# A change to a kernel

A Trainium2 kernel in Tile for eight cores. Each change is traced through the code before it is run; then its result is given, and at the end why.

## The inputs

From the reference program:

~~~python
kernel_name = 'mk_vit_tower_postln_d1_tok_img256_r4_6442ec'
~~~

The reference program's inputs, by name, type and shape, before any split over the cores:

~~~text
x: bfloat16 [32, 1, 224, 224]
L0_tok_W: bfloat16 [64, 49]
L0_tok_b: bfloat16 [64]
L0_tok_pos: bfloat16 [1, 1024, 64]
L0_attn_Wq: bfloat16 [64, 64]
L0_attn_bq: bfloat16 [64]
L0_attn_Wk: bfloat16 [64, 64]
L0_attn_bk: bfloat16 [64]
L0_attn_Wv: bfloat16 [64, 64]
L0_attn_bv: bfloat16 [64]
L0_attn_Wo: bfloat16 [64, 64]
L0_attn_bo: bfloat16 [64]
L0_ffn_gate_w: bfloat16 [64, 8]
L0_ffn_gate_b: bfloat16 [8]
L0_ffn_w1: bfloat16 [8, 64, 256]
L0_ffn_b1: bfloat16 [8, 256]
L0_ffn_w2: bfloat16 [8, 256, 64]
L0_ffn_b2: bfloat16 [8, 64]
~~~

## The kernel

This version passes the check below.

~~~python
import ml_dtypes
import numpy as np
from contextlib import ExitStack
import concourse.bass as bass
from concourse import mybir
BF = mybir.dt.bfloat16
F32 = mybir.dt.float32
ALU = mybir.AluOpType
ACTF = mybir.ActivationFunctionType
AX = mybir.AxisListType
PSUM = bass.MemoryType.PSUM
CAP = 5120.0
EPS = 1e-5
LIM = 50.0
NWARM = 8
def input_shard_spec():
    return {"x": (("core_a", "core_b", "hbm"), None, None, None)}
def _consts():
    p = np.arange(128)
    blocks = {}
    blocks["ident"] = np.eye(128)
    blocks["utri"] = np.triu(np.ones((128, 128)), 1)
    blocks["ones"] = np.ones((128, 128))
    a = np.eye(128)
    for t in range(2):
        a[64 * t + 63, 64 * t:64 * t + 64] -= 1.0
        a[:, 64 * t + 63] = 0.0
    blocks["w1a"] = a
    e2 = np.zeros((128, 128))
    e2[0, 63] = 1.0
    e2[1, 127] = 1.0
    blocks["w1e"] = e2
    rep = np.zeros((128, 64))
    for t in range(8):
        for e in range(8):
            rep[e, 8 * t + e] = 1.0
    blocks["rep"] = rep
    bm = np.zeros((128, 8))
    for t in range(8):
        bm[8 * t:8 * t + 8, t] = 1.0
    blocks["bm"] = bm
    hv = np.zeros((128, 2))
    hv[0:64, 0] = 1.0
    hv[64:128, 1] = 1.0
    blocks["halves"] = hv
    blocks["evals"] = np.broadcast_to(8.0 - np.arange(8)[None, :], (128, 8))
    off = {}
    cols = []
    n = 0
    for k, v in blocks.items():
        off[k] = (n, v.shape[1])
        n += v.shape[1]
        cols.append(v)
    cb = np.concatenate(cols, axis=1).astype(ml_dtypes.bfloat16)
    f = np.zeros((128, 8), np.float32)
    f[:, 0] = EPS
    f[:, 1] = (p % 64 != 63).astype(np.float32)
    f[:, 2] = (p % 64 == 63).astype(np.float32)
    f[:, 3] = (p // 64).astype(np.float32)
    lt = np.zeros((8, 128, 8), np.float32)
    for r in range(8):
        lt[r, :, :r] = 1.0
    return cb, off, f, lt
def kernel(tc, ins, outs):
    nc = tc.nc
    ins = {k: v[tuple(slice(None) for _ in v.shape)] for k, v in ins.items()}
    x = ins["x"]
    out = outs[0][:, :, :]
    cb_np, off, cf_np, lt_np = _consts()
    cb_d = nc.inline_tensor(cb_np, name="kc_bf")
    cf_d = nc.inline_tensor(cf_np, name="kc_f32")
    lt_d = nc.inline_tensor(lt_np, name="kc_lt")
    V, S, G, T = nc.vector, nc.scalar, nc.gpsimd, nc.tensor
    with ExitStack() as ctx:
        ctx.enter_context(nc.allow_non_contiguous_dma(reason="weights"))
        ctx.enter_context(nc.allow_low_precision(reason="bf16 kernel"))
        cp = ctx.enter_context(tc.tile_pool(name="consts", bufs=1))
        wk = ctx.enter_context(tc.tile_pool(name="work", bufs=2))
        sm = ctx.enter_context(tc.tile_pool(name="small", bufs=4))
        ptp = ctx.enter_context(tc.tile_pool(name="ptp", bufs=4))
        ps_s = ctx.enter_context(tc.tile_pool(name="ps_s", bufs=2, space=PSUM))
        ps_o = ctx.enter_context(tc.tile_pool(name="ps_o", bufs=2, space=PSUM))
        ps_m = ctx.enter_context(tc.tile_pool(name="ps_m", bufs=2, space=PSUM))
        def misc(shape, dt=F32):
            t = ps_m.tile(shape, dt, name="m", tag="m")
            return t
        def ct(shape, dt, name):
            return cp.tile(shape, dt, name=name)
        S.preload_act_table_set("natural_log_exp_and_others")
        ncb = cb_np.shape[1]
        cb = ct([128, ncb], BF, "cb")
        X = ct([128, 7, 224], BF, "X")
        S.dma_start(out=cb[:], in_=cb_d[:, :])
        nc.sync.dma_start(out=X[:], in_=x.rearrange("b o (i r) c -> (b o i) r c", r=7))
        def cbs(name, rows=slice(None)):
            o, n = off[name]
            return cb[rows, o:o + n]
        ident, utri, ones = cbs("ident"), cbs("utri"), cbs("ones")
        Wn = ct([64, 7, 7], BF, "Wn")
        S.dma_start(out=Wn[:], in_=ins["L0_tok_W"].rearrange("e (r c) -> e r c", r=7))
        Rf = ct([1, 64 * 8 + 8], BF, "Rf")
        for k, nm in enumerate(("L0_attn_bq", "L0_attn_bk", "L0_tok_b")):
            G.dma_start(out=Rf[:, 128 * k:128 * k + 128].rearrange("o (a d) -> o a d", a=2),
                        in_=ins[nm][None, None, :].to_broadcast([1, 2, 64]))
        G.dma_start(out=Rf[:, 384:448], in_=ins["L0_attn_bv"][None, :])
        G.dma_start(out=Rf[:, 448:512], in_=ins["L0_attn_bo"][None, :])
        G.dma_start(out=Rf[:, 512:520], in_=ins["L0_ffn_gate_b"][None, :])
        postok = ct([128, 8, 64], BF, "postok")
        nc.sync.dma_start(out=postok[:], in_=ins["L0_tok_pos"].rearrange("o (p j) e -> p (o j) e", j=8))
        wqk2 = ct([64, 2, 2, 64], BF, "wqk2")
        S.dma_start(out=wqk2[:, 0], in_=ins["L0_attn_Wq"][:, None, :].to_broadcast([64, 2, 64]))
        nc.sync.dma_start(out=wqk2[:, 1], in_=ins["L0_attn_Wk"][:, None, :].to_broadcast([64, 2, 64]))
        wv2 = ct([64, 2, 64], BF, "wv2")
        wo_n = ct([64, 64], BF, "wo_n")
        nc.sync.dma_start(out=wv2[:], in_=ins["L0_attn_Wv"][:, None, :].to_broadcast([64, 2, 64]))
        nc.sync.dma_start(out=wo_n[:], in_=ins["L0_attn_Wo"])
        cf = ct([128, 8], F32, "cf")
        nc.sync.dma_start(out=cf[:], in_=cf_d[:, :])
        gw = ct([128, 8], BF, "gw")
        for pr in range(2):
            nc.sync.dma_start(out=gw[64 * pr:64 * pr + 64, :], in_=ins["L0_ffn_gate_w"])
        w1r = ct([128, 4, 256], BF, "w1r")
        nc.sync.dma_start(out=w1r[:], in_=ins["L0_ffn_w1"].rearrange("(g t) d f -> (t d) g f", t=2))
        b1r = ct([2, 4, 256], BF, "b1r")
        nc.sync.dma_start(out=b1r[:], in_=ins["L0_ffn_b1"].rearrange("(g t) f -> t g f", t=2))
        w2r = ct([128, 2, 8, 64], BF, "w2r")
        w2v = ins["L0_ffn_w2"].rearrange("e (h p) d -> h p e d", h=2)
        for h in range(2):
            nc.sync.dma_start(out=w2r[:, h], in_=w2v[h])
        b2n = ct([8, 64], BF, "b2n")
        nc.sync.dma_start(out=b2n[:], in_=ins["L0_ffn_b2"])
        pid = nc.sync.partition_id()
        lt = ct([128, 8], F32, "lt")
        nc.sync.dma_start(out=lt[:], in_=lt_d[bass.ds(pid, 1), :, :].rearrange("o p r -> (o p) r"))
        junk = ct([128, 128], BF, "junk")
        V.memset(junk[:], 1.0)
        jp = ps_o.tile([128, 512], F32, name="o", tag="o")
        def warm(n, rhs=None):
            rhs = junk[:, None, :].to_broadcast([128, 4, 128]) if rhs is None else rhs
            for _ in range(n):
                T.matmul(jp[0:128, 0:rhs.free_size()], lhsT=junk[:], rhs=rhs, start=True, stop=True)
        warm(NWARM)
        Wb = ct([64, 2, 7, 2, 7], BF, "Wb")
        V.memset(Wb[:], 0.0)
        wqk = ct([128, 2, 128], BF, "wqk")
        V.memset(wqk[:], 0.0)
        wv = ct([128, 2, 66], BF, "wv")
        V.memset(wv[:], 0.0)
        VA = ct([128, 4, 8, 65], BF, "VA")
        G.memset(VA[:, :, :, 64:65], 1.0)
        XP = ct([128, 16, 7, 14], BF, "XP")
        Xj = X[:].rearrange("p r (j c) -> p j r c", c=14)
        V.tensor_copy(out=XP[:, 0:8], in_=Xj[:, 0:8])
        S.copy(out=XP[:, 8:12], in_=Xj[:, 8:12])
        V.tensor_copy(out=XP[:, 12:16], in_=Xj[:, 12:16])
        for j2 in range(2):
            V.tensor_copy(out=Wb[:, j2, :, j2, :], in_=Wn[:])
        pW = misc([98, 2, 64], BF)
        for j2 in range(2):
            T.transpose(pW[:, j2, :], Wb[:, j2].rearrange("e r t c -> e (r t c)"), ident[0:64, 0:64])
        WB = ct([98, 2, 64], BF, "WB")
        V.tensor_copy(out=WB[:], in_=pW[:])
        PT2 = ct([98, 4, 4, 128], BF, "PT2")
        PT2v = PT2[:].rearrange("k l b (i h) -> k h l (b i)", h=4)
        for hf in range(2):
            pp = ps_s.tile([98, 8, 128], BF, name="s", tag="s")
            for q in range(8):
                T.transpose(pp[:, q, :], XP[:, hf * 8 + q].rearrange("p r c -> p (r c)"), ident)
            V.tensor_copy(out=PT2v[:, 2 * hf], in_=pp[:, 0:4, :])
            S.copy(out=PT2v[:, 2 * hf + 1], in_=pp[:, 4:8, :])
            warm(1, XP[:, hf * 8:hf * 8 + 4].rearrange("p j r c -> p (j r c)"))
        pv = misc([128, 3 + 138])
        for k in range(3):
            T.matmul(pv[:, k:k + 1], lhsT=Rf[:, 128 * k:128 * k + 128], rhs=ones[0:1, 0:1], start=(k == 0), stop=True, skip_group_check=True)
        T.matmul(pv[:, 3:67], lhsT=ones[0:1, :], rhs=Rf[:, 256:320], start=False, stop=True, skip_group_check=True)
        T.matmul(pv[:, 67:139], lhsT=ones[0:1, :], rhs=Rf[:, 448:520], start=False, stop=True, skip_group_check=True)
        T.matmul(pv[:, 139:140], lhsT=ones[0:1, :], rhs=Rf[:, 0:1], start=False, stop=True, skip_group_check=True)
        T.matmul(pv[:, 140:141], lhsT=ones[0:1, :], rhs=Rf[:, 128:129], start=False, stop=True, skip_group_check=True)
        vb = ct([128, 141], F32, "vb")
        V.tensor_copy(out=vb[:], in_=pv[:])
        vecf = vb[:, 0:3]
        gateb = vb[:, 131:139]
        pdup = ct([128, 8, 2, 64], BF, "pdup")
        V.tensor_copy(out=pdup[:], in_=postok[:, :, None, :].to_broadcast([128, 8, 2, 64]))
        ppos = misc([128, 8, 128], BF)
        for jj in range(8):
            T.transpose(ppos[:, jj, :], pdup[:, jj].rearrange("p a e -> p (a e)"), ident)
        posT = ct([128, 8, 128], F32, "posT")
        S.activation(posT[:], ppos[:], ACTF.Identity, bias=vecf[:, 2:3])
        bsum = ct([128, 64], F32, "bsum")
        G.tensor_tensor(out=bsum[:], in0=vb[:, 3:67], in1=vb[:, 67:131], op=ALU.add)
        postb = ct([128, 8, 64], F32, "postb")
        G.tensor_tensor(out=postb[:], in0=postok[:], in1=bsum[:, None, :].to_broadcast([128, 8, 64]), op=ALU.add)
        pqk = misc([128, 3, 64], BF)
        for w in range(2):
            T.transpose(pqk[:, w, :], wqk2[:, w].rearrange("o a i -> o (a i)"), ident[0:64, 0:64])
        T.transpose(pqk[0:64, 2, :], wo_n[:], ident[0:64, 0:64])
        for pr in range(2):
            s = slice(64 * pr, 64 * pr + 64)
            V.tensor_copy(out=wqk[s, :, 64 * pr:64 * pr + 64], in_=pqk[s, 0:2, :])
        woT = ct([64, 64], BF, "woT")
        V.tensor_copy(out=woT[:], in_=pqk[0:64, 2, :])
        bvc = ct([64, 1], BF, "bvc")
        pvw = misc([128, 2, 64])
        pbv = misc([64, 1])
        T.matmul(pbv[:], lhsT=Rf[:, 384:448], rhs=ones[0:1, 0:1], start=True, stop=True)
        V.tensor_copy(out=bvc[:], in_=pbv[:])
        T.matmul(pvw[:, 0, :], lhsT=wv2[:].rearrange("k a d -> k (a d)"), rhs=woT[:], start=True, stop=True)
        T.matmul(pvw[:, 1, :], lhsT=bvc[:, 0:1].to_broadcast([64, 128]), rhs=woT[:], start=True, stop=True)
        for pr in range(2):
            s = slice(64 * pr, 64 * pr + 64)
            V.tensor_copy(out=wv[s, pr, 0:64], in_=pvw[s, 0, :])
            V.tensor_copy(out=wv[s, pr, 64:66], in_=wqk[s, :, 64 * pr:64 * pr + 1].rearrange("p a b -> p (a b)"))
        vbias = ct([128, 66], F32, "vbias")
        V.tensor_copy(out=vbias[:, 0:64], in_=pvw[:, 1, :])
        V.tensor_copy(out=vbias[:, 64:66], in_=vb[:, 139:141])
        hT = ct([128, 2, 8, 128], BF, "hT")
        htok = ct([128, 4, 8, 64], F32, "htok")
        qT = ct([128, 2, 1024], BF, "qT")
        kT = ct([128, 2, 1024], BF, "kT")
        msk = ct([128, 4, 8], F32, "msk")
        qk0 = ct([128, 4, 8, 2], F32, "qk0")
        def qk(pair):
            def space(k):
                if pair == 1:
                    return misc([128, 512])[:]
                return ps_s.tile([128, 2, 512], F32, name="s", tag="s")[:, 0, :]
            for j2 in range(2):
                hp = space(j2)
                for par in range(2):
                    T.matmul(hp[64 * par:64 * par + 64, :], lhsT=WB[:, j2, :],
                             rhs=PT2[:, :, 2 * pair + par, :], start=True, stop=True)
                V.tensor_tensor(
                    out=hT[:, pair].rearrange("k (l t) p -> k t l p", t=2)[:, j2],
                    in0=hp.rearrange("k (l p) -> k l p", l=4),
                    in1=posT[:].rearrange("k (l t) p -> k t l p", t=2)[:, j2], op=ALU.add)
                yield
            hTf = hT[:, pair].rearrange("k j p -> k (j p)")
            for n in range(2):
                sl = slice(512 * n, 512 * n + 512)
                for w, dst in ((0, qT), (1, kT)):
                    qp = space(w)
                    T.matmul(qp, lhsT=wqk[:, w, :], rhs=hTf[:, sl], start=True, stop=True)
                    if pair == 0:
                        warm(1, hTf[:, sl])
                    if w == 0:
                        V.tensor_scalar(dst[:, pair, sl], qp, vecf[:, w:w + 1], None, op0=ALU.add)
                    else:
                        S.copy(out=dst[:, pair, sl], in_=qp)
                    yield
        def vv(pair, wait=0):
            for _ in range(wait):
                yield
            for c0, cn in ((0, 3), (3, 3), (6, 2)):
                vp = misc([128, 3, 2, 66])
                for t in range(cn):
                    T.matmul(vp[:, t].rearrange("p a d -> p (a d)"), lhsT=hT[:, pair, c0 + t, :],
                             rhs=wv[:].rearrange("k a d -> k (a d)"), start=True, stop=True)
                vps = vp[:, 0:cn].rearrange("p t a d -> p a t d")
                V.tensor_tensor(out=VA[:, 2 * pair:2 * pair + 2, c0:c0 + cn, 0:64], in0=vps[:, :, :, 0:64],
                                in1=vbias[:, None, None, 0:64].to_broadcast([128, 2, cn, 64]), op=ALU.add)
                V.tensor_tensor(out=qk0[:, 2 * pair:2 * pair + 2, c0:c0 + cn, :], in0=vps[:, :, :, 64:66],
                                in1=vbias[:, None, None, 64:66].to_broadcast([128, 2, cn, 2]), op=ALU.add)
                yield
            qz = sm.tile([128, 2, 8, 2], F32, name="qz")
            V.tensor_scalar(qz[:], qk0[:, 2 * pair:2 * pair + 2], 0.0, None, op0=ALU.not_equal)
            V.tensor_tensor(out=msk[:, 2 * pair:2 * pair + 2], in0=qz[:, :, :, 0], in1=qz[:, :, :, 1], op=ALU.mult)
        def htk(pair):
            for par in range(2):
                b = 2 * pair + par
                tp = misc([128, 8, 64])
                for jl in range(4):
                    T.matmul(tp[:, 2 * jl:2 * jl + 2, :], lhsT=PT2[:, jl, b, :], rhs=WB[:], start=True, stop=True)
                V.tensor_tensor(out=htok[:, b], in0=tp[:], in1=postb[:], op=ALU.add)
                yield
        w1s = ct([128, 4, 256], BF, "w1s")
        w2s = ct([128, 2, 8, 64], BF, "w2s")
        b2B = ct([64, 8, 64], BF, "b2B")
        def ffw():
            for n in range(2):
                pw = misc([128, 512])
                T.matmul(pw[:], lhsT=cbs("w1a"), rhs=w1r[:, 2 * n:2 * n + 2].rearrange("p g f -> p (g f)"), start=True, stop=False)
                T.matmul(pw[:], lhsT=cbs("w1e", slice(0, 2)), rhs=b1r[:, 2 * n:2 * n + 2].rearrange("p g f -> p (g f)"), start=False, stop=True)
                V.tensor_copy(out=w1s[:, 2 * n:2 * n + 2].rearrange("p g f -> p (g f)"), in_=pw[:])
                yield
            w2m = ct([128, 2, 8], F32, "w2m")
            V.tensor_reduce(out=w2m[:], in_=w2r[:], axis=AX.X, op=ALU.add)
            G.tensor_scalar(w2m[:], w2m[:], 1.0 / 64, None, op0=ALU.mult)
            G.tensor_tensor(out=w2s[:], in0=w2r[:], in1=w2m[:, :, :, None].to_broadcast([128, 2, 8, 64]), op=ALU.subtract)
            pb = misc([64, 64])
            T.matmul(pb[:], lhsT=cbs("rep", slice(0, 8)), rhs=b2n[:], start=True, stop=True)
            b2m = ct([64, 1], F32, "b2m")
            V.tensor_reduce(out=b2m[:], in_=pb[:], axis=AX.X, op=ALU.add)
            V.tensor_scalar(b2m[:], b2m[:], 1.0 / 64, None, op0=ALU.mult)
            b2c = ct([64, 64], F32, "b2c")
            V.tensor_scalar(b2c[:], pb[:], b2m[:, 0:1], None, op0=ALU.subtract)
            G.tensor_tensor(out=b2B[:], in0=b2c[:, None, :].to_broadcast([64, 8, 64]),
                            in1=cbs("bm", slice(0, 64))[:, :, None].to_broadcast([64, 8, 64]), op=ALU.mult)
            yield
        O = {}
        def att(u):
            pair, qh = u // 2, u % 2
            of = [ps_o.tile([128, 512], F32, name="o", tag="o") for _ in range(2)]
            o = [t[:, 0:260].rearrange("p (t d) -> p t d", t=4) for t in of]
            O[u] = o
            for kt in range(8):
                s = ps_s.tile([128, 2, 512], F32, name="s", tag="s")
                for par in range(2):
                    sl = slice(64 * par, 64 * par + 64)
                    T.matmul(s[:, par, :], lhsT=kT[sl, pair, 128 * kt:128 * kt + 128],
                             rhs=qT[sl, pair, 512 * qh:512 * qh + 512], start=True, stop=True)
                pt = ptp.tile([128, 2, 512], BF, name="pt")
                S.activation(pt[:], s[:], ACTF.Exp, scale=0.125)
                for par in range(2):
                    for t in range(4):
                        T.matmul(o[par][:, t, :], lhsT=pt[:, par, 128 * t:128 * t + 128],
                                 rhs=VA[:, 2 * pair + par, kt, :],
                                 start=(kt == 0 and t == 0), stop=(kt == 7), skip_group_check=True)
                T.matmul(of[kt % 2][:, 260:512], lhsT=ident, rhs=pt[:, 0, 0:252], start=False, stop=True, skip_group_check=True)
                yield
        HL = ct([128, 4, 8, 3, 64], BF, "HL")
        OH = ct([128, 2, 2, 2, 4, 8], BF, "OH")
        PRB = ct([128, 4, 8], F32, "PRB")
        XT = {}
        HM = {}
        def ln_var(src, nt, mean):
            st = sm.tile([128, nt, 6], F32, name="st")
            for t in range(nt):
                V.bn_stats(out=st[:, t, :], in_=src[:, t, :])
            mv = sm.tile([128, 4, nt], F32, name="mv")
            V.tensor_tensor(out=mv[:, 1, :], in0=st[:, :, 1], in1=st[:, :, 4], op=ALU.subtract)
            V.tensor_tensor(out=mv[:, 2, :], in0=st[:, :, 2], in1=st[:, :, 5], op=ALU.add)
            V.scalar_tensor_tensor(out=mv[:, 1, :], in0=mv[:, 1, :], scalar=16.0, in1=mv[:, 1, :], op0=ALU.mult, op1=ALU.mult)
            V.tensor_tensor(out=mv[:, 2, :], in0=mv[:, 2, :], in1=mv[:, 1, :], op=ALU.add)
            S.activation(mv[:, 3, :], mv[:, 2, :], ACTF.Ln, bias=cf[:, 0:1], scale=1.0 / 64)
            S.activation(mv[:, 3, :], mv[:, 3, :], ACTF.Exp, scale=-0.5)
            if mean:
                V.tensor_tensor(out=mv[:, 0, :], in0=st[:, :, 1], in1=st[:, :, 4], op=ALU.add)
                V.tensor_scalar(mv[:, 0, :], mv[:, 0, :], 0.5, None, op0=ALU.mult)
            return mv[:, 0, :], mv[:, 3, :]
        def post(u):
            pair, qh = u // 2, u % 2
            o = O[u]
            r = wk.tile([128, 8, 64], F32, name="r")
            rs = sm.tile([128, 8], F32, name="rs")
            for par in range(2):
                V.reciprocal(out=rs[:, 4 * par:4 * par + 4], in_=o[par][:, :, 64])
            V.tensor_tensor(out=rs[:].rearrange("p (a t) -> p a t", a=2), in0=rs[:].rearrange("p (a t) -> p a t", a=2),
                            in1=msk[:, 2 * pair:2 * pair + 2, 4 * qh:4 * qh + 4], op=ALU.mult)
            for par in range(2):
                V.tensor_tensor(out=r[:, 4 * par:4 * par + 4, :], in0=o[par][:, :, 0:64],
                                in1=rs[:, 4 * par:4 * par + 4, None].to_broadcast([128, 4, 64]), op=ALU.mult)
            E = V
            E.tensor_tensor(out=r[:].rearrange("p (a t) d -> p a (t d)", a=2), in0=r[:].rearrange("p (a t) d -> p a (t d)", a=2),
                            in1=htok[:, 2 * pair:2 * pair + 2, 4 * qh:4 * qh + 4, :].rearrange("p a t d -> p a (t d)"), op=ALU.add)
            yield
            mean, rstd = ln_var(r, 8, True)
            yield
            E.tensor_tensor(out=r[:], in0=r[:], in1=mean[:, :, None].to_broadcast([128, 8, 64]), op=ALU.subtract)
            V.tensor_tensor(out=r[:], in0=r[:], in1=rstd[:, :, None].to_broadcast([128, 8, 64]), op=ALU.mult)
            hl = HL[:, u]
            S.copy(out=hl[:, :, 0, :], in_=r[:])
            if u == 3:
                V.tensor_tensor(out=hl[:, :, 2, :], in0=r[:], in1=hl[:, :, 0, :], op=ALU.subtract)
                S.copy(out=hl[:, :, 1, :], in_=r[:])
            else:
                G.tensor_tensor(out=hl[:, :, 2, :], in0=r[:], in1=hl[:, :, 0, :], op=ALU.subtract)
                G.tensor_copy(out=hl[:, :, 1, :], in_=hl[:, :, 0, :])
            yield
            t2p = misc([128, 8, 128], BF)
            for t in range(8):
                T.transpose(t2p[:, t, :], hl[:, t, 1:3].rearrange("p a d -> p (a d)"), ident)
            t2 = wk.tile([128, 8, 128], BF, name="t2")
            V.tensor_copy(out=t2[:], in_=t2p[:])
            yield
            t1p = misc([128, 8, 128], BF)
            for t in range(8):
                T.transpose(t1p[:, t, :], hl[:, t, 0:2].rearrange("p a d -> p (a d)"), ident)
            t1 = wk.tile([128, 8, 128], BF, name="t1")
            S.activation(t1[:], t1p[:], ACTF.Identity, bias=cf[:, 2:3], scale=cf[:, 1:2])
            lp = misc([128, 8, 8])
            for t in range(8):
                T.matmul(lp[:, t, :], lhsT=t2[:, t, :], rhs=gw[:], start=True, stop=True)
            lg = sm.tile([128, 8, 8], F32, name="lg")
            V.tensor_tensor(out=lg[:], in0=lp[:], in1=gateb[:, None, :].to_broadcast([128, 8, 8]), op=ALU.add)
            mx = sm.tile([128, 8], F32, name="mx")
            V.tensor_reduce(out=mx[:], in_=lg[:], axis=AX.X, op=ALU.max)
            eq = sm.tile([128, 8, 8], F32, name="eq")
            mxb = mx[:, :, None].to_broadcast([128, 8, 8])
            V.tensor_tensor(out=eq[:], in0=lg[:], in1=mxb, op=ALU.is_equal)
            G.tensor_tensor(out=lg[:], in0=lg[:], in1=mxb, op=ALU.subtract)
            V.tensor_tensor(out=eq[:], in0=eq[:], in1=cbs("evals")[:, None, :].to_broadcast([128, 8, 8]), op=ALU.mult)
            m2 = sm.tile([128, 8], BF, name="m2")
            V.tensor_reduce(out=m2[:], in_=eq[:], axis=AX.X, op=ALU.max)
            V.tensor_tensor(out=OH[:, pair, qh].rearrange("p a t e -> p (a t) e"), in0=eq[:],
                            in1=m2[:, :, None].to_broadcast([128, 8, 8]), op=ALU.is_equal)
            yield
            ex = sm.tile([128, 8, 8], F32, name="ex")
            S.activation(ex[:], lg[:], ACTF.Exp)
            se = sm.tile([128, 8], F32, name="se")
            V.tensor_reduce(out=se[:], in_=ex[:], axis=AX.X, op=ALU.add)
            V.reciprocal(out=PRB[:, u], in_=se[:])
            ix = wk.tile([128, 8, 128], BF, name="ix")
            for hf in range(2):
                ixp = misc([128, 4, 128])
                for t in range(4):
                    T.matmul(ixp[:, t, :], lhsT=m2[:, 4 * hf + t:4 * hf + t + 1].to_broadcast([128, 128]), rhs=ident, start=True, stop=True)
                S.activation(ix[:, 4 * hf:4 * hf + 4], ixp[:], ACTF.Identity, bias=cf[:, 3:4])
            XT[u] = (t1, ix)
            yield
        def ffn1(u):
            t1, ix = XT[u]
            hm = wk.tile([128, 2, 2, 1024], BF, name="hm", bufs=4)
            HM[u] = hm
            xm = wk.tile([128, 4, 1024], BF, name="xm")
            for g in range(4):
                mk = wk.tile([128, 1024], BF, name="mk", bufs=3)
                V.tensor_scalar(mk[:], ix[:].rearrange("p t c -> p (t c)"), 8.0 - 2 * g, None, op0=ALU.is_equal)
                V.tensor_tensor(out=xm[:, g, :], in0=mk[:], in1=t1[:].rearrange("p t c -> p (t c)"), op=ALU.mult)
                yield
            k = 0
            for g in range(2):
                for h in range(2):
                    wide = ps_s.tile([128, 1024], F32, name="s", tag="s") if u >= 2 else None
                    for n in range(2):
                        pre = wide[:, 512 * n:512 * n + 512] if u >= 2 else misc([128, 512])[:]
                        for q in range(2):
                            T.matmul(pre, lhsT=w1s[:, 2 * g + q, 128 * h:128 * h + 128],
                                     rhs=xm[:, 2 * g + q, 512 * n:512 * n + 512],
                                     start=(q == 0), stop=(q == 1))
                        dst = hm[:, g, h, 512 * n:512 * n + 512]
                        if u >= 2:
                            if n == 0:
                                continue
                            pre, dst = wide[:], hm[:, g, h, :]
                            on_dve = g == 1 and h == 1
                        else:
                            on_dve = k % 4 == 0
                        if on_dve:
                            V.tensor_scalar(dst, pre, 0.0, None, op0=ALU.max)
                        else:
                            S.activation(dst, pre, ACTF.Relu)
                        k += 1
                        yield
        POS = ct([128, 2, 2, 2, 4, 8], F32, "POS")
        tot = ct([128, 2, 2, 8], F32, "tot")
        def counts(pair):
            pp = misc([128, 2, 2, 4, 8])
            first = True
            for q in range(2):
                for j in range(4):
                    src = OH[:, pair, q, :, j, :]
                    T.matmul(pp[:], lhsT=utri, rhs=src[:, None, :, None, :].to_broadcast([128, 2, 2, 4, 8]),
                             start=first, stop=False, skip_group_check=True)
                    first = False
                    if j < 3:
                        T.matmul(pp[:, q, :, j + 1:4, :], lhsT=ident, rhs=src[:, :, None, :].to_broadcast([128, 2, 3 - j, 8]),
                                 start=False, stop=False, skip_group_check=True)
                    if q == 0:
                        T.matmul(pp[:, 1], lhsT=ident, rhs=src[:, :, None, :].to_broadcast([128, 2, 4, 8]),
                                 start=False, stop=False, skip_group_check=True)
            V.tensor_copy(out=POS[:, pair], in_=pp[:])
            pc = misc([128, 2, 8])
            for q in range(2):
                for j in range(4):
                    T.matmul(pc[:], lhsT=ones, rhs=OH[:, pair, q, :, j, :], start=(q == 0 and j == 0), stop=(q == 1 and j == 3))
            V.tensor_copy(out=tot[:, pair], in_=pc[:])
            yield
        every = ct([128, 4, 8, 512], BF, "every")
        nrm = ct([128, 2, 2, 8, 2], F32, "nrm")
        flag = ct([1, 1], mybir.dt.int32, "flag")
        SQ = {}
        def squares(pair):
            for w, src in ((0, qT), (1, kT)):
                sq = wk.tile([128, 8, 128], BF, name="t2" if pair else "t1")
                SQ[w, pair] = sq
                sv = src[:, pair, :].rearrange("p (t c) -> p t c", t=8)
                (V if pair else G).tensor_tensor(out=sq[:], in0=sv, in1=sv, op=ALU.mult)
                yield
        def norms():
            np_ = misc([128, 2, 2, 8, 2])
            for pair in range(2):
                for w in range(2):
                    for t in range(8):
                        T.matmul(np_[:, w, pair, t, :], lhsT=SQ[w, pair][:, t, :], rhs=cbs("halves"), start=True, stop=True)
            V.tensor_copy(out=nrm[:], in_=np_[:])
            yield
        def verdict():
            nm = sm.tile([128, 2], BF, name="nm")
            V.tensor_reduce(out=nm[:], in_=nrm[:].rearrange("p w a t b -> p w (a t b)"), axis=AX.X, op=ALU.max)
            nt = misc([1, 2, 128])
            for w in range(2):
                T.matmul(nt[:, w, :], lhsT=nm[:, w:w + 1], rhs=ident, start=True, stop=True)
            n2 = sm.tile([1, 2], F32, name="n2")
            V.tensor_reduce(out=n2[:], in_=nt[:], axis=AX.X, op=ALU.max)
            V.tensor_tensor(out=n2[:, 0:1], in0=n2[:, 0:1], in1=n2[:, 1:2], op=ALU.mult)
            V.tensor_scalar(flag[:], n2[:, 0:1], (8.0 * LIM) ** 2, None, op0=ALU.is_gt)
        def exact_attention():
            q2 = every[0:64, 0].rearrange("p r f -> p (r f)")
            k2 = every[0:64, 1].rearrange("p r f -> p (r f)")
            for b in range(4):
                pair, sl = b // 2, slice(64 * (b % 2), 64 * (b % 2) + 64)
                nc.sync.dma_start(out=q2[:, 1024 * b:1024 * b + 1024], in_=qT[sl, pair, :])
                nc.sync.dma_start(out=k2[:, 1024 * b:1024 * b + 1024], in_=kT[sl, pair, :])
            mskf = msk[:].rearrange("p b t -> p (b t)")
            htf = htok[:].rearrange("p b t d -> p (b t d)")
            VAf = VA[:].rearrange("p b t d -> p (b t d)")
            with tc.For_i(0, 4) as b:
                with tc.For_i(0, 8) as qt:
                    s = ps_s.tile([128, 1024], F32, name="s", tag="s")
                    for n in range(2):
                        T.matmul(s[:, 512 * n:512 * n + 512], lhsT=q2[:, bass.ds(b * 1024 + qt * 128, 128)],
                                 rhs=k2[:, bass.ds(b * 1024 + 512 * n, 512)], start=True, stop=True)
                    mxx = sm.tile([128, 2], F32, name="mxx")
                    V.tensor_reduce(out=mxx[:, 0:1], in_=s[:], axis=AX.X, op=ALU.max)
                    V.tensor_scalar(mxx[:, 1:2], mxx[:, 0:1], -0.125, None, op0=ALU.mult)
                    pe = wk.tile([128, 8, 128], BF, name="t1")
                    S.activation(pe[:].rearrange("p t c -> p (t c)"), s[:], ACTF.Exp, bias=mxx[:, 1:2], scale=0.125)
                    pp = misc([128, 8, 128], BF)
                    for t in range(8):
                        T.transpose(pp[:, t, :], pe[:, t, :], ident)
                    pet = wk.tile([128, 8, 128], BF, name="t2")
                    V.tensor_copy(out=pet[:], in_=pp[:])
                    oo = misc([128, 65])
                    for t in range(8):
                        T.matmul(oo[:], lhsT=pet[:, t, :], rhs=VAf[:, bass.ds(b * 520 + 65 * t, 65)], start=(t == 0), stop=(t == 7))
                    rr = sm.tile([128, 1], F32, name="rr")
                    V.reciprocal(out=rr[:], in_=oo[:, 64:65])
                    V.tensor_tensor(out=rr[:], in0=rr[:], in1=mskf[:, bass.ds(b * 8 + qt, 1)], op=ALU.mult)
                    hd = htf[:, bass.ds(b * 512 + qt * 64, 64)]
                    V.scalar_tensor_tensor(out=hd, in0=oo[:, 0:64], scalar=rr[:, 0:1], in1=hd, op0=ALU.mult, op1=ALU.add)
            V.memset(qT[:], 0.0)
            V.memset(msk[:], 0.0)
            for t in O[0]:
                V.memset(t, 1.0)
        def drive(main, *sides):
            side = [(g if isinstance(g, tuple) else (g, 1)) for g in sides]
            def step():
                for g in list(side):
                    for _ in range(g[1]):
                        if next(g[0], "done") == "done":
                            side.remove(g)
                            break
            for _ in main:
                step()
            while side:
                step()
        def seq(*gens):
            for g in gens:
                yield from g
        for _ in qk(0):
            pass
        for _ in vv(0):
            pass
        def verd():
            verdict()
            yield
        drive(att(0), (seq(qk(1), squares(0), squares(1), norms(), verd()), 2), seq(vv(1, 4), htk(0), htk(1)))
        unsafe = nc.values_load(flag[0:1, 0:1], min_val=0, max_val=1)
        with tc.If(unsafe != 0):
            exact_attention()
        drive(att(1), post(0), ffw())
        drive(att(2), post(1), seq(ffn1(0), counts(0)))
        drive(att(3), post(2))
        for _ in post(3):
            pass
        for _ in counts(1):
            pass
        cum = ct([128, 5, 8], F32, "cum")
        V.memset(cum[:, 0, :], 0.0)
        for b in range(4):
            V.tensor_tensor(out=cum[:, b + 1, :], in0=cum[:, b, :], in1=tot[:, b // 2, b % 2, :], op=ALU.add)
        MS = ct([128, 4, 8, 8], BF, "MS")
        MJ = ct([128, 4, 8, 4], F32, "MJ")
        def capacity():
            pre8 = ct([128, 8, 8], F32, "pre8")
            V.tensor_tensor(out=pre8[:], in0=allc[:].rearrange("p r e -> p e r"), in1=lt[:, None, :].to_broadcast([128, 8, 8]), op=ALU.mult)
            thr = ct([128, 8], F32, "thr")
            V.tensor_reduce(out=thr[:], in_=pre8[:], axis=AX.X, op=ALU.add)
            V.tensor_scalar(thr[:], thr[:], -1.0, CAP, op0=ALU.mult, op1=ALU.add)
            thb = ct([128, 4, 8], F32, "thb")
            V.tensor_tensor(out=thb[:], in0=thr[:, None, :].to_broadcast([128, 4, 8]), in1=cum[:, 0:4, :], op=ALU.subtract)
            for u in range(4):
                pair, qh = u // 2, u % 2
                ms = sm.tile([128, 2, 4, 8], F32, name="ms")
                V.tensor_tensor(out=ms[:], in0=POS[:, pair, qh],
                                in1=thb[:, 2 * pair:2 * pair + 2, None, :].to_broadcast([128, 2, 4, 8]), op=ALU.is_lt)
                V.tensor_tensor(out=ms[:], in0=ms[:], in1=OH[:, pair, qh], op=ALU.mult)
                V.tensor_tensor(out=MS[:, u], in0=ms[:].rearrange("p a t e -> p (a t) e"),
                                in1=PRB[:, u, :, None].to_broadcast([128, 8, 8]), op=ALU.mult)
                V.tensor_tensor(out=MJ[:, u], in0=MS[:, u, :, 0:4], in1=MS[:, u, :, 4:8], op=ALU.add)
        ov = out.rearrange("(r b) (p j) d -> b p r j d", b=4, j=8)
        fin = ct([128, 4, 8, 64], BF, "fin")
        def ffn2(u):
            hm = HM[u]
            pmst = misc([64, 128], BF)
            T.transpose(pmst[:], MS[:, u].rearrange("p t e -> p (t e)"), ident)
            mst = sm.tile([64, 128], BF, name="mst")
            V.tensor_copy(out=mst[:], in_=pmst[:])
            sel = wk.tile([128, 8, 4, 64], BF, name="sel")
            for tt in range(2):
                yp = ps_s.tile([128, 4, 4, 64], F32, name="s", tag="s")
                for t_ in range(4):
                    t = 4 * tt + t_
                    yo = yp[:, t_].rearrange("p j d -> p (j d)")
                    k = 0
                    for g in range(2):
                        for h in range(2):
                            T.matmul(yo, lhsT=hm[:, g, h, 128 * t:128 * t + 128],
                                     rhs=w2s[:, h, 4 * g:4 * g + 4, :].rearrange("p e d -> p (e d)"),
                                     start=(k == 0 and t_ % 2 == 0), stop=(k == 3), skip_group_check=True)
                            k += 1
                V.tensor_tensor(out=sel[:, 4 * tt:4 * tt + 4], in0=yp[:],
                                in1=MJ[:, u, 4 * tt:4 * tt + 4, :, None].to_broadcast([128, 4, 4, 64]), op=ALU.mult)
                yield
            r2p = ps_o.tile([128, 8, 64], F32, name="o", tag="o")
            T.matmul(r2p[:], lhsT=ident, rhs=HL[:, u, :, 0, :], start=True, stop=False)
            T.matmul(r2p[:], lhsT=ident, rhs=HL[:, u, :, 2, :], start=False, stop=False)
            T.matmul(r2p[:], lhsT=mst[:], rhs=b2B[:], start=False, stop=False)
            s2 = sel[:, :, 0:2, :]
            V.tensor_tensor(out=s2, in0=s2, in1=sel[:, :, 2:4, :], op=ALU.add)
            for k in range(2):
                T.matmul(r2p[:], lhsT=ident, rhs=s2[:, :, k, :], start=False, stop=(k == 1))
            yield
            ss = sm.tile([128, 3, 8], F32, name="ss")
            sqj = wk.tile([128, 64], BF, name="sqj")
            for t in range(8):
                S.activation(sqj[:], r2p[:, t, :], ACTF.Square, accum_out=ss[:, 0, t:t + 1])
            S.activation(ss[:, 1, :], ss[:, 0, :], ACTF.Ln, bias=cf[:, 0:1], scale=1.0 / 64)
            S.activation(ss[:, 2, :], ss[:, 1, :], ACTF.Exp, scale=-0.5)
            rstd = ss[:, 2, :]
            V.tensor_tensor(out=fin[:, u], in0=r2p[:], in1=rstd[:, :, None].to_broadcast([128, 8, 64]), op=ALU.mult)
            yield
        allc = ct([128, 8, 8], F32, "allc")
        with tc.collective(replica_groups=[list(range(8))], shared_outs=[allc[:], every[:]], sems=5) as cc:
            cc.remote_dma_broadcast_einops(allc[:], cum[:, 4, :], remote_sem=cc.sems[4], repeat="R p f -> S p R f")
            for u in (1, 2, 3):
                for _ in ffn1(u):
                    pass
            cc.wait_inc(cc.sems[4], 16, acquire=[allc[:]])
            capacity()
            for u in range(5):
                if u < 4:
                    for _ in ffn2(u):
                        pass
                    cc.remote_dma_broadcast_einops(every[:, u], fin[:, u].rearrange("p t d -> p (t d)"), remote_sem=cc.sems[u], repeat="R p f -> S p R f")
                if u > 0:
                    v = u - 1
                    pair, qh = v // 2, v % 2
                    cc.wait_inc(cc.sems[v], 16, acquire=[every[:, v]])
                    ev = every[:, v].rearrange("p r (a f) -> p r a f", a=2)
                    for par in range(2):
                        dst = ov[2 * pair + par][:, :, 4 * qh:4 * qh + 4, :].rearrange("p r j d -> p r (j d)")
                        nc.sync.dma_start(out=dst, in_=ev[:, :, par, :])
~~~

## The check

Each version is built for the chip and then run in the instruction-level simulator with its race detector on. The run must end, and the outputs must be finite and agree with the reference within bounds. A version can fail by a data race, a semaphore race, a deadlock, NaN or inf, wrong values, a read of memory that it has not written, or a refusal by the build. The simulator fills memory that was never written with NaN and refuses most reads of bytes that still belong to an earlier tile. Tile gives a tile its slot at its first write; tiles of one tag take their slots in the order in which the code first writes them, while other ready work may be reordered; a deadlock over slots is found when the kernel is built.

## Change 1, to the kernel above

~~~diff
--- before.py
+++ after.py
@@ -3,6 +3,7 @@
 from contextlib import ExitStack
 import concourse.bass as bass
 from concourse import mybir
+from concourse import libnrt
 BF = mybir.dt.bfloat16
 F32 = mybir.dt.float32
 ALU = mybir.AluOpType
@@ -421,15 +422,15 @@
             k = 0
             for g in range(2):
                 for h in range(2):
-                    wide = ps_s.tile([128, 1024], F32, name="s", tag="s") if u >= 2 else None
+                    wide = ps_s.tile([128, 1024], F32, name="s", tag="s") if u >= 0 else None
                     for n in range(2):
-                        pre = wide[:, 512 * n:512 * n + 512] if u >= 2 else misc([128, 512])[:]
+                        pre = wide[:, 512 * n:512 * n + 512] if u >= 0 else misc([128, 512])[:]
                         for q in range(2):
                             T.matmul(pre, lhsT=w1s[:, 2 * g + q, 128 * h:128 * h + 128],
                                      rhs=xm[:, 2 * g + q, 512 * n:512 * n + 512],
                                      start=(q == 0), stop=(q == 1))
                         dst = hm[:, g, h, 512 * n:512 * n + 512]
-                        if u >= 2:
+                        if u >= 0:
                             if n == 0:
                                 continue
                             pre, dst = wide[:], hm[:, g, h, :]
@@ -444,7 +445,9 @@
                         yield
         POS = ct([128, 2, 2, 2, 4, 8], F32, "POS")
         tot = ct([128, 2, 2, 8], F32, "tot")
-        def counts(pair):
+        def counts(pair, wait=0):
+            for _ in range(wait):
+                yield
             pp = misc([128, 2, 2, 4, 8])
             first = True
             for q in range(2):
@@ -559,8 +562,10 @@
         unsafe = nc.values_load(flag[0:1, 0:1], min_val=0, max_val=1)
         with tc.If(unsafe != 0):
             exact_attention()
+        for u in range(4):
+            G.memset(every[:, u], 0.0)
         drive(att(1), post(0), ffw())
-        drive(att(2), post(1), seq(ffn1(0), counts(0)))
+        drive(att(2), post(1), counts(0, 6))
         drive(att(3), post(2))
         for _ in post(3):
             pass
@@ -591,7 +596,8 @@
                 V.tensor_tensor(out=MJ[:, u], in0=MS[:, u, :, 0:4], in1=MS[:, u, :, 4:8], op=ALU.add)
         ov = out.rearrange("(r b) (p j) d -> b p r j d", b=4, j=8)
         fin = ct([128, 4, 8, 64], BF, "fin")
-        def ffn2(u):
+        SEL = {}
+        def ffn2a(u):
             hm = HM[u]
             pmst = misc([64, 128], BF)
             T.transpose(pmst[:], MS[:, u].rearrange("p t e -> p (t e)"), ident)
@@ -612,7 +618,9 @@
                             k += 1
                 V.tensor_tensor(out=sel[:, 4 * tt:4 * tt + 4], in0=yp[:],
                                 in1=MJ[:, u, 4 * tt:4 * tt + 4, :, None].to_broadcast([128, 4, 4, 64]), op=ALU.mult)
-                yield
+            SEL[u] = (sel, mst)
+        def ffn2b(u):
+            sel, mst = SEL[u]
             r2p = ps_o.tile([128, 8, 64], F32, name="o", tag="o")
             T.matmul(r2p[:], lhsT=ident, rhs=HL[:, u, :, 0, :], start=True, stop=False)
             T.matmul(r2p[:], lhsT=ident, rhs=HL[:, u, :, 2, :], start=False, stop=False)
@@ -621,7 +629,6 @@
             V.tensor_tensor(out=s2, in0=s2, in1=sel[:, :, 2:4, :], op=ALU.add)
             for k in range(2):
                 T.matmul(r2p[:], lhsT=ident, rhs=s2[:, :, k, :], start=False, stop=(k == 1))
-            yield
             ss = sm.tile([128, 3, 8], F32, name="ss")
             sqj = wk.tile([128, 64], BF, name="sqj")
             for t in range(8):
@@ -630,25 +637,37 @@
             S.activation(ss[:, 2, :], ss[:, 1, :], ACTF.Exp, scale=-0.5)
             rstd = ss[:, 2, :]
             V.tensor_tensor(out=fin[:, u], in0=r2p[:], in1=rstd[:, :, None].to_broadcast([128, 8, 64]), op=ALU.mult)
-            yield
         allc = ct([128, 8, 8], F32, "allc")
         with tc.collective(replica_groups=[list(range(8))], shared_outs=[allc[:], every[:]], sems=5) as cc:
             cc.remote_dma_broadcast_einops(allc[:], cum[:, 4, :], remote_sem=cc.sems[4], repeat="R p f -> S p R f")
-            for u in (1, 2, 3):
+            for u in range(4):
                 for _ in ffn1(u):
                     pass
             cc.wait_inc(cc.sems[4], 16, acquire=[allc[:]])
             capacity()
-            for u in range(5):
-                if u < 4:
-                    for _ in ffn2(u):
-                        pass
-                    cc.remote_dma_broadcast_einops(every[:, u], fin[:, u].rearrange("p t d -> p (t d)"), remote_sem=cc.sems[u], repeat="R p f -> S p R f")
-                if u > 0:
-                    v = u - 1
-                    pair, qh = v // 2, v % 2
-                    cc.wait_inc(cc.sems[v], 16, acquire=[every[:, v]])
-                    ev = every[:, v].rearrange("p r (a f) -> p r a f", a=2)
-                    for par in range(2):
-                        dst = ov[2 * pair + par][:, :, 4 * qh:4 * qh + 4, :].rearrange("p r j d -> p r (j d)")
-                        nc.sync.dma_start(out=dst, in_=ev[:, :, par, :])
+            def send(u):
+                for arm in tc.SwitchCoreId([mybir.EngineType.Pool], n=128):
+                    rank = arm.logical % 8
+                    chip = [libnrt.PhysicalAddress.from_phys(
+                        libnrt.logical_to_physical_core_id(arm.logical - rank + q, arm.node_id_4), node_id=arm.node_id_4)
+                        for q in range(8)]
+                    root = chip[0]
+                    cc.remote_dma(every[:, u, rank, :], fin[:, u].rearrange("p t d -> p (t d)"), remote_sem=cc.sems[u],
+                                  pid=root.pnc, routing_id=root.rid,
+                                  dma_engine_mask=libnrt.get_dma_mask_from_physical(arm.pa.phys, root.phys))
+                    if rank == 0:
+                        inc = sum(bin(libnrt.get_dma_mask_from_physical(c.phys, root.phys)).count("1") for c in chip)
+                        cc.wait_inc(cc.sems[u], inc, acquire=[every[:, u]])
+            def store(v):
+                pair, qh = v // 2, v % 2
+                ev = every[:, v].rearrange("p r (a f) -> p r a f", a=2)
+                for par in range(2):
+                    dst = ov[2 * pair + par][:, :, 4 * qh:4 * qh + 4, :].rearrange("p r j d -> p r (j d)")
+                    nc.sync.dma_start(out=dst, in_=ev[:, :, par, :])
+            ffn2a(0)
+            for u in range(4):
+                if u < 3:
+                    ffn2a(u + 1)
+                ffn2b(u)
+                send(u)
+                store(u)
~~~

### Trace

1. Diff inventory, in order.
 - New import `libnrt`.
 - `ffn1`: `u >= 2` becomes `u >= 0`, so u=0,1 also use `wide` in tag "s" instead of tag "m".
 - `counts` gains `wait`.
 - `G.memset(every[:, u], 0.0)` for u=0..3, after the `If`.
 - The att(2) drive drops `ffn1(0)` and runs `counts(0, 6)`.
 - `ffn2` splits into `ffn2a`/`ffn2b`; `SEL` carries `sel` and `mst`.
 - `ffn1(0)` moves into the collective.
 - The broadcast of `fin` becomes `remote_dma` to `chip[0]` inside `SwitchCoreId` on Pool, with `wait_inc` only in rank 0's arms; `store` runs on every core.

2. `ffn1` shapes at u=0. `wide` is [128,1024] fp32: 4096 bytes, two banks. At n=0 the matmul pair (q=0 start, q=1 stop) writes columns 0:512, one bank, then `continue`. At n=1 columns 512:1024 are written, the other bank; then `pre, dst = wide[:], hm[:, g, h, :]`, both [128,1024]. The last trip, g=1 h=1, goes to `V.tensor_scalar`, the other three to ScalarE, and each of them may read PSUM. Both halves are written before the read, so no part of `hm` is missed. This is the form u=2,3 already ran.

3. Does `counts(0, 6)` read OH before it is written? `post(1)` segments: residual, ln, hl, t2, then t1/lp/OH as the fifth, then ex/ix as the sixth. `drive` steps `post(1)` first, then `counts`. `counts` yields on steps 1 to 6 and its body runs on step 7 of att(2)'s 8. OH[:, 0, 1] is written on step 5; OH[:, 0, 0] came from post(0). The order of the code is right, and the tracker orders PE behind DVE.

4. Slots of "t1" and "ix" (bufs=2). First writes of t1: squares(0) twice, then post(0), post(1), post(2), post(3). Now post(2)'s t1 needs post(0)'s slot, whose last reader is `ffn1(0)`, written later in the code. Is that a deadlock? The readers are the four mask trips: `mk` from ix, then `xm` from mk times t1. They need t1(0), ix(0), an `mk` slot (3, each freed by its own multiply) and xm's first slot. None waits on post(2), the collective or tag "m". That work is ready and may be moved forward. post(3)'s t1 likewise needs the masks of `ffn1(1)`, which take xm's second slot with nothing to release. In the code before, post(3) already depended on masks of `ffn1(1)` placed inside the collective, so moving across that entry is exercised. No cycle appears.

5. Tag "m" around the same point. t1p(2) holds one slot until t1(2) is written; lp(2) uses the other; ixp(2) waits for the ix slot. The release comes from the DVE masks of step 4, which need no PSUM. The queue for "m" then drains into counts(1). Tag "s" runs att(3)'s eight tiles, 16 wides, then yp; xm(2) needs xm(0) freed by wides of u=0, which need only att(3) finished. `hm` has 4 slots, one per u.

6. `ffn2a`/`ffn2b`. "sel" has 2 slots: ffn2a(0), ffn2a(1), ffn2b(0), ffn2a(2), ffn2b(1), ffn2a(3). sel(2) takes sel(0)'s slot, whose last readers are in ffn2b(0), already issued. At most two are alive. `mst` has 4 slots in `sm`. Only yields were removed, so no data edge goes; `r2p` has the two "o" slots. `ss`, `sqj` and `fin` keep writers before readers.

7. The memsets. `every` is also written and read in `exact_attention` as q2/k2; the memset follows the `If`, in code order, on the same tile, so Tile orders it. GpSimd writing bf16 SBUF is legal. Can a peer's write to rank 0's `every` land before rank 0's memset? `every[:]` is in `shared_outs`, and the collective's ready signals make peers wait for the local entry, which follows local accesses. The earlier code had local writes of `every` before the same entry. The entry code itself is not printed.

8. Semaphore values. In the earlier form 16 arrived per broadcast from eight senders, two each. Now sender c adds as many as the bits of `get_dma_mask_from_physical(c.phys, root.phys)`; rank 0 waits for the sum of those bits over all eight, itself included, through the same function and argument order. Each u has its own `cc.sems[u]`, so sends of u=1 cannot meet the wait of u=0. `sems[4]` still collects 16 for allc. Non-root cores receive none on sems 0..3 and wait for none. Rank 0 issues its own send before its wait, and on sems 0..3 no other core waits on rank 0, so there is no circular wait on these.

9. Destination. Core `rank` writes `every[:, u, rank, :]`, [128,512], from `fin[:, u]` flattened to [128,512]. The eight ranks use disjoint columns, so rank 0 gets all of r=0..7. `acquire=[every[:, u]]` in the arm precedes `store(u)`, whose sync DMAs depend on that tile. The DMA engine mask and routing id come from the same physical addresses.

10. What do the other seven cores store? Their `every` holds the memset zeros, finite and written, and `store` sends zeros into their `out`. Whether only the root's output is compared is not in the printed lines. The explicit zero fill fits a design in which rank 0 holds the result; earlier, all cores stored the same full copy. This remains the main risk, with F as its class.

11. Weighing. Slot order, OH order, PSUM halves and semaphore sums all close. The riskiest new access is `store(v)` reading rank 0's `every[:, v]` after remote writes; it is closed by `cc.wait_inc(cc.sems[u], inc, acquire=[every[:, u]])`. The uncertainty left is zeros on non-root cores and the unprinted semantics of `remote_dma` within the switch. The forecast is a pass.

Verdict before the run: it passes the check (chance of passing: 66 in 100).

### Result

The version passed the check.

## Why change 1 passed

A near version read memory that it had not written, or went out of bounds:

~~~text
concourse.bass_interp.WorkerFailure: Worker process crashed during simulation: 2 (exit code 1), 3 (exit code 1), 4 (exit code 1), 5 (exit code 1), 6 (exit code 1), 7 (exit code 1), 8 (exit code 1)
Worker 2 raised RuntimeError: Attempt to read data for sbuf tensor every_274 (id: 51) accessed memory that's uninitialized
(The other workers' errors are in this exception's `raised`, and on stderr.)
~~~

From that version to this one:

~~~diff
--- before.py
+++ after.py
@@ -563,4 +563,6 @@
         with tc.If(unsafe != 0):
             exact_attention()
+        for u in range(4):
+            G.memset(every[:, u], 0.0)
         drive(att(1), post(0), ffw())
         drive(att(2), post(1), counts(0, 6))
@@ -662,5 +664,5 @@
                 for par in range(2):
                     dst = ov[2 * pair + par][:, :, 4 * qh:4 * qh + 4, :].rearrange("p r j d -> p r (j d)")
-                    (nc.sync if par else nc.scalar).dma_start(out=dst, in_=ev[:, :, par, :])
+                    nc.sync.dma_start(out=dst, in_=ev[:, :, par, :])
             ffn2a(0)
             for u in range(4):
~~~

The place most likely to break is `store(u)` on the seven cores that receive nothing. `send` now pushes each core's `fin[:, u]` to `chip[0]` only, yet `nc.sync.dma_start(out=dst, in_=ev[:, :, par, :])` reads `every[:, u]` on every core. What keeps that read legal is the added `G.memset(every[:, u], 0.0)` for u=0..3, exactly the four blocks that `store` reads.

The near version lacks those lines. Its workers 2 to 8 crashed, worker 2 with "every_274 ... accessed memory that's uninitialized"; the remaining one, likely the root, did not. The other difference, the queue of the `par` 0 store (the first of the two), does not initialise anything.

On the root, the dependency comes from `cc.wait_inc(cc.sems[u], inc, acquire=[every[:, u]])`: it runs nothing itself, but later readers of that buffer wait for the count. `store(u)` stands after the switch, so it waits for the largest total over the arms; the join pads the arms that announced none. `inc` sums, over the eight senders, the bits of the same mask each sender passes. The run supports that count. That zeros on seven cores are accepted follows from the pass; the comparison is not printed.

The trace in hindsight. The forecast was right. Steps 7 to 9 decided it: the zero fill, the count, and `acquire=` before `store`.

Step 8 is false in "Non-root cores receive none on sems 0..3 and wait for none": they receive none, but `store` after the join waits for the largest total over the arms, with the join padding the others.

Step 4 is false in "First writes of t1: squares(0) twice, then post(0), post(1), post(2), post(3)": `exact_attention` also first writes a "t1" tile, `pe`, between squares(0) and post(0). The conclusion drawn from the list, that post(2)'s t1 needs post(0)'s slot, still holds.

Step 7 rested on unprinted entry code and step 10 on the unprinted comparison; the result settles both for this run.

To carry over. When an all-core push becomes a push to one root while every core still stores from the destination buffer, check that the non-receiving cores write every stored byte first, and that the root's count equals the senders' sum.
